# A change to a kernel

A Trainium2 kernel in Tile for eight cores. Each change is traced through the code before it is run; then its result is given, and at the end why.

## The inputs

From the reference program:

~~~python
kernel_name = 'mk_hybrid_d1_jaxref_r8_50ffb7'
~~~

The reference program's inputs, by name, type and shape, before any split over the cores:

~~~text
L0_attn_a_x: bfloat16 [16, 256, 128]
L0_attn_a_Wq: bfloat16 [128, 128]
L0_attn_a_Wk: bfloat16 [128, 128]
L0_attn_a_Wv: bfloat16 [128, 128]
L0_attn_a_Wo: bfloat16 [128, 128]
L0_attn_a_bo: bfloat16 [128]
L0_attn_a_rel_emb: bfloat16 [32, 16]
L0_attn_b_Wq: bfloat16 [128, 1024]
L0_attn_b_Wkv: bfloat16 [128, 2048]
L0_attn_b_Wout: bfloat16 [1024, 128]
L0_attn_b_bout: bfloat16 [128]
L0_ffn_gate_w: bfloat16 [16, 128]
L0_ffn_Wg: bfloat16 [16, 256, 128]
L0_ffn_Wu: bfloat16 [16, 256, 128]
L0_ffn_Wd: bfloat16 [16, 128, 256]
L0_ffn_Ws_g: bfloat16 [256, 128]
L0_ffn_Ws_u: bfloat16 [256, 128]
L0_ffn_Ws_d: bfloat16 [128, 256]
~~~

## The kernel

This version passes the check below.

~~~python
import math
from contextlib import nullcontext
import ml_dtypes
import numpy as np
import concourse.bass as bass
from concourse import mybir
from concourse.ap import AP
F32 = mybir.dt.float32
BF = mybir.dt.bfloat16
FH = mybir.dt.float16
FR = mybir.dt.float32r
U32 = mybir.dt.uint32
ACTF = mybir.ActivationFunctionType
OP = mybir.AluOpType
AX = mybir.AxisListType
PSUM = bass.MemoryType.PSUM
NEG = -1.0e30
def input_shard_spec():
    return {"L0_attn_a_x": (("core_a", "core_b", "hbm"), None, None)}
def _const_arrays():
    cols = {}
    parts = []
    pos = 0
    def put(name, a):
        nonlocal pos
        full = np.zeros((128, a.shape[1]), np.float32)
        full[: a.shape[0]] = a
        cols[name] = (pos, a.shape[1])
        parts.append(full)
        pos += a.shape[1]
    put("ident", np.eye(128, dtype=np.float32))
    put("rev", np.eye(128, dtype=np.float32)[::-1])
    split = pos
    p = np.arange(128)
    put("triu", (p[:, None] <= p[None, :]).astype(np.float32))
    e = np.arange(16)
    put("wmask", np.tile((e[None, None, :] == 4 * np.arange(4)[None, :, None] + (p // 32)[:, None, None]).reshape(128, 64), (1, 1)).astype(np.float32))
    put("slot", np.tile(np.repeat(np.arange(1, 33, dtype=np.float32), 16)[None, :], (128, 1)))
    pair = (p % 32) // 2
    inv = 1.0 / 10000.0 ** (np.arange(0, 32, 2, dtype=np.float64) / 32)
    ang = np.arange(256)[None, :] * inv[pair][:, None]
    put("cos", np.cos(ang))
    put("sin", np.sin(ang) * np.where(p % 2 == 0, -1.0, 1.0)[:, None])
    n = np.arange(384) - 127
    nn = np.maximum(n, 1).astype(np.float32)
    large = 16 + (np.log(nn / np.float32(16)).astype(np.float32) / np.float32(math.log(8.0)) * np.float32(16)).astype(np.int32)
    bucket = np.where(n < 16, np.maximum(n, 0), np.minimum(large, 31))
    oh = np.zeros((33, 384), np.float32)
    for m in range(384):
        if n[m] >= 0:
            oh[bucket[m], m] = 1.0
        else:
            oh[32, m] = NEG
    return np.concatenate(parts, axis=1).astype(ml_dtypes.bfloat16), cols, split, oh.astype(ml_dtypes.bfloat16)
def chain(*gens):
    for g in gens:
        yield from g
def drive(*streams):
    todo = [[t, n, g] for n, (t, g) in enumerate(streams)]
    while todo:
        cur = min(todo, key=lambda e: (e[0], e[1]))
        try:
            cur[0] += next(cur[2])
        except StopIteration:
            todo.remove(cur)
class Gen:
    def __init__(self, tc, ins, outs, pools):
        self.tc, self.nc, self.ins, self.outs = tc, tc.nc, ins, outs
        self.per, self.wk, self.sm, self.ps2, self.ps1, ps0 = pools
        bank = ps0.tile([128, 512], F32, name="bank")
        self.misc = [bank[:, 128 * b : 128 * b + 128] for b in range(2)]
    def mm(self, *a, **k):
        self.last_mm = self.nc.tensor.matmul(*a, **k).ins
        return self.last_mm
    def cst(self, name, rows=128):
        o, w = self.cols[name]
        return self.ct[0:rows, o : o + w]
    def setup(self):
        nc, per, ins = self.nc, self.per, self.ins
        arr, self.cols, cut, buck = _const_arrays()
        xb = per.tile([128, 4, 128], BF, name="xb")
        xs = ins["L0_attn_a_x"][:].rearrange("b (s p) d -> p b s d", p=128)
        self.ct = per.tile([128, arr.shape[1]], BF, name="ct")
        tab = nc.inline_tensor(arr, name="cst_tab")
        btab = nc.inline_tensor(buck, name="cst_bucket")
        bk = per.tile([33, 384], BF, name="bk")
        rel = per.tile([33, 16], BF, name="rel")
        nc.vector.memset(rel[:], 1.0)
        wa = per.tile([128, 4, 128], BF, name="wa")
        self.wa = wa
        nc.sync.dma_start(out=bk[:], in_=btab[:])
        nc.scalar.dma_start(out=rel[0:32, :], in_=ins["L0_attn_a_rel_emb"][:])
        nc.sync.dma_start(out=xb[:, 0:2, :], in_=xs[:, 0])
        nc.sync.dma_start(out=xb[:, 2:4, :], in_=xs[:, 1])
        nc.scalar.dma_start(out=self.ct[:, 0:cut], in_=tab[:, 0:cut])
        nc.scalar.dma_start(out=wa[:, 1, :], in_=ins["L0_attn_a_Wk"][:])
        nc.scalar.dma_start(out=wa[:, 0, :], in_=ins["L0_attn_a_Wq"][:])
        nc.scalar.dma_start(out=wa[:, 2, :], in_=ins["L0_attn_a_Wv"][:])
        self.xb = xb
        self.x = [per.tile([128, 2, 128], F32, name=f"x{b}") for b in range(2)]
        self.den = per.tile([128, 136], F32, name="den")
        self.ones = per.tile([128, 128], BF, name="ones")
        nc.vector.memset(self.ones[:], 1.0)
        self.warm = per.tile([128, 512], BF, name="warm")
        nc.vector.memset(self.warm[:], 1.0)
        self.mhalf = per.tile([128, 2], F32, name="mhalf")
        nc.vector.memset(self.mhalf[:], -0.5)
        self.onesf = per.tile([32, 128], F32, name="onesf")
        nc.vector.memset(self.onesf[:], 1.0)
        self.va = []
        for b in range(2):
            v = per.tile([128, 2, 16, 18], FH, name=f"va{b}")
            nc.vector.memset(v[:], 1.0)
            self.va.append(v)
        self.wkm = per.tile([128, 4, 128], BF, name="wkm")
        nc.vector.memset(self.wkm[:], 0.0)
        for k in range(4):
            nc.vector.tensor_copy(
                self.wkm[:, k].rearrange("p (g k e) -> p g k e", g=4, k=4)[:, :, k, :],
                wa[:, 1, :].rearrange("p (g k e) -> p g k e", g=4, k=4)[:, :, k, :],
            )
        pt = self.ps1.tile([128, 512], F32, name="pj")
        self.mm(pt[0:16, 0:384], lhsT=rel[:], rhs=bk[:], start=True, stop=True)
        tb = per.tile([16, 384], BF, name="tb")
        nc.scalar.copy(tb[:], pt[0:16, 0:384])
        junk = self.ps1.tile([128, 512], F32, name="pj")
        for _ in range(8):
            self.mm(junk[:], lhsT=self.ones[:], rhs=self.warm[:], start=True, stop=True)
        scr = nc.dram_tensor("toeplitz", [16, 384], BF)
        nc.sync.dma_start(out=scr[:], in_=tb[:])
        self.tp = per.tile([128, 16, 256], BF, name="tp")
        for k in range(4):
            nc.sync.dma_start(out=self.tp[:, k:16:4, :], in_=AP(scr, 384 * k, [[1, 128], [384 * 4, 4], [1, 256]]))
        nc.sync.dma_start(out=wa[:, 3, :], in_=ins["L0_attn_a_Wo"][:])
        bias = per.tile([1, 2, 128], BF, name="bias")
        nc.sync.dma_start(out=bias[:, 0, :], in_=ins["L0_attn_a_bo"][:].rearrange("(o d) -> o d", o=1))
        nc.sync.dma_start(out=bias[:, 1, :], in_=ins["L0_attn_b_bout"][:].rearrange("(o d) -> o d", o=1))
        self.bias = bias
        def transposed(name, src, rows, cols):
            t = per.tile([128, cols // 128, rows], BF, name=name)
            nc.sync.dma_start_transpose(out=t[:], in_=src)
            return t
        nc.sync.dma_start(out=self.ct[:, cut:], in_=tab[:, cut:])
        self.gwT = transposed("gwT", ins["L0_ffn_gate_w"][:], 16, 128)
        self.wsg = transposed("wsg", ins["L0_ffn_Ws_g"][:], 256, 128)
        self.wsu = transposed("wsu", ins["L0_ffn_Ws_u"][:], 256, 128)
        self.wg = transposed("wg", ins["L0_ffn_Wg"][:].rearrange("e f d -> (e f) d"), 4096, 128)
        self.wu = transposed("wu", ins["L0_ffn_Wu"][:].rearrange("e f d -> (e f) d"), 4096, 128)
        self.wsd = transposed("wsd", ins["L0_ffn_Ws_d"][:], 128, 256)
        self.wd = transposed("wd", ins["L0_ffn_Wd"][:].rearrange("e d f -> (e d) f"), 2048, 256)
        wq = per.tile([128, 1024], BF, name="wq")
        nc.sync.dma_start(out=wq[:], in_=ins["L0_attn_b_Wq"][:])
        wkv = per.tile([128, 2048], BF, name="wkv")
        nc.sync.dma_start(out=wkv[:], in_=ins["L0_attn_b_Wkv"][:])
        self.wo = per.tile([128, 8, 128], BF, name="wo")
        nc.sync.dma_start(out=self.wo[:], in_=ins["L0_attn_b_Wout"][:].rearrange("(c p) d -> p c d", p=128))
        self.wqk = (wq, wkv)
        self.wv = wkv
    def consts_a(self):
        nc, per = self.nc, self.per
        self.identf = per.tile([128, 128], F32, name="identf")
        nc.vector.tensor_copy(self.identf[:], self.cst("ident"))
    def consts_late(self):
        nc, per = self.nc, self.per
        self.woa = per.tile([128, 128], F32, name="woa")
        nc.gpsimd.tensor_copy(self.woa[:], self.wa[:, 3, :])
        self.identh = per.tile([128, 128], FH, name="identh")
        nc.gpsimd.tensor_copy(self.identh[:], self.cst("ident"))
        self.gwf = per.tile([128, 16], F32, name="gwf")
        self.mean = per.tile([128, 128], BF, name="mean")
        nc.gpsimd.memset(self.mean[:], 1.0 / 128)
    def gate_weights(self):
        nc = self.nc
        with self.tc.issue_after(self.mark):
            pt = self.ps1.tile([128, 512], F32, name="pj")
            self.mm(pt[:, 0:16], lhsT=self.mean[:], rhs=self.gwT[:, 0, :], start=True, stop=True)
        nc.vector.tensor_tensor(self.gwf[:], self.gwT[:, 0, :], pt[:, 0:16], OP.subtract)
    def rope_weights(self):
        nc, per = self.nc, self.per
        self.wrot = per.tile([128, 2, 3, 512], BF, name="wrot")
        with self.tc.issue_after(self.rs_mark):
            self.rope_copies()
    def rope_copies(self):
        nc = self.nc
        for i, w in enumerate(self.wqk):
            w4 = w[:, 0:1024].rearrange("p (h v r two) -> p h v r two", h=16, v=2, two=2)
            o = self.wrot[:, i].rearrange("p v (h r two) -> p v h r two", h=16, two=2)
            nc.gpsimd.tensor_copy(o[:, 0], w4[:, :, 0])
            nc.gpsimd.tensor_copy(o[:, 1, :, :, 0], w4[:, :, 0, :, 1])
            nc.gpsimd.tensor_copy(o[:, 1, :, :, 1], w4[:, :, 0, :, 0])
            nc.gpsimd.tensor_copy(o[:, 2], w4[:, :, 1])
    def load_x(self, b):
        self.nc.vector.tensor_copy(self.x[b][:], self.xb[:, 2 * b : 2 * b + 2, :])
    def stats(self, b, mult=1.0):
        nc, sm = self.nc, self.sm
        x = self.x[b]
        st = sm.tile([128, 2, 6], F32, name="st")
        mv = sm.tile([128, 2, 2], F32, name="mv")
        for s in range(2):
            d = nc.vector.bn_stats(out=st[:, s, :], in_=x[:, s, :])
        for s in range(2):
            d = nc.vector.bn_aggr(out=mv[:, s, :], in_=st[:, s, :])
        ve = sm.tile([128, 2], F32, name="ve")
        nc.vector.tensor_scalar(ve[:], mv[:, :, 1], scalar1=1e-5, scalar2=mult, op0=OP.add, op1=OP.mult)
        rs = sm.tile([128, 2], F32, name="rs")
        d = nc.gpsimd.tensor_tensor(rs[:], ve[:], self.mhalf[:], OP.pow)
        return mv, rs
    def norm(self, b, dtype, mult=1.0, eng=None, st=None):
        nc, wk = self.nc, self.wk
        x = self.x[b]
        mv, rs = st or self.stats(b, mult)
        xn = wk.tile([128, 2, 128], dtype, name="xn" if dtype == F32 else "xnh")
        for s in range(2):
            (eng or nc.vector).tensor_scalar(xn[:, s, :], x[:, s, :], scalar1=mv[:, s, 0:1], scalar2=rs[:, s : s + 1], op0=OP.subtract, op1=OP.mult)
        return xn
    def flip(self, xn):
        pt = self.ps1.tile([128, 512], F32, name="pj")
        for s in range(2):
            self.nc.tensor.transpose(pt[:, s * 128 : s * 128 + 128], in_=xn[:, s, :], identity=self.identf[:])
        return pt[:, 0:256]
    def transpose_to(self, dst, srcs, copy, dtype=BF):
        pt = self.ps1.tile([128, 1024], dtype, name="pj")
        n = len(srcs) * 128
        for i, s in enumerate(srcs):
            self.nc.tensor.transpose(pt[:, i * 128 : i * 128 + 128], in_=s, identity=self.identh[:] if dtype == FH else self.cst("ident"))
        copy(dst, pt[:, 0:n])
    def row_max_neg(self, mx):
        nc = self.nc
        nm = self.sm.tile([128, 2, 16], BF, name="nm")
        nc.vector.tensor_scalar(nm[:], mx[:], scalar1=-1.0, scalar2=None, op0=OP.mult)
        pt = self.ps1.tile([128, 1024], BF, name="pj")
        for qt in range(2):
            nc.tensor.transpose(pt[0:16, qt * 128 : qt * 128 + 128], in_=nm[:, qt, :], identity=self.cst("ident"))
        o = self.wk.tile([128, 256], BF, name="nmT")
        nc.vector.memset(o[:], 0.0)
        nc.vector.tensor_copy(o[0:16, :], pt[0:16, 0:256])
        return o
    def pick(self, h):
        return self.cst("ident")[:, h : h + 1].to_broadcast([128, 128])
    def check(self, flag):
        nc, sm = self.nc, self.sm
        cl = self.wk.tile([128, 136], F32, name="cl", tag="den")
        nc.vector.tensor_scalar(cl[:, 0:64], self.den[:, 0:64], scalar1=1e-25, scalar2=1e3, op0=OP.max, op1=OP.min)
        nc.vector.tensor_scalar(cl[:, 64:136], self.den[:, 64:136], scalar1=1e-25, scalar2=1e25, op0=OP.max, op1=OP.min)
        nc.vector.tensor_tensor(cl[:], cl[:], self.den[:], OP.not_equal)
        bad = sm.tile([128, 1], BF, name="bad")
        nc.vector.tensor_reduce(out=bad[:], in_=cl[:], axis=AX.X, op=OP.max)
        pt = self.ps1.tile([128, 512], F32, name="pj")
        self.mm(pt[0:1, 0:1], lhsT=bad[:], rhs=self.ones[:, 0:1], start=True, stop=True)
        nc.vector.tensor_copy(flag, pt[0:1, 0:1])
    def bias_a(self, sc, h0, mark=None):
        nc = self.nc
        rev = self.cst("rev")
        with self.tc.issue_after(mark) if mark else nullcontext():
            for gg in range(2):
                h = h0 + 4 * gg
                self.mm(sc[:, gg, 0:256], lhsT=rev, rhs=self.tp[:, h, :], start=True, stop=False, skip_group_check=True)
                self.mm(sc[:, gg, 256:384], lhsT=rev, rhs=self.tp[:, h, 0:128], start=False, stop=False, skip_group_check=True)
    def attn_a(self, b, safe):
        nc, wk, sm = self.nc, self.wk, self.sm
        x, va = self.x[b], self.va[b]
        xT = self.flip(self.norm(b, F32, mult=8 ** 0.5))
        hi = wk.tile([128, 256], BF, name="hi")
        lo = wk.tile([128, 256], BF, name="lo")
        nc.scalar.copy(hi[:], xT)
        nc.vector.tensor_tensor(lo[:], xT, hi[:], OP.subtract)
        hl = (hi, lo)
        yield 3.5
        pq = self.ps1.tile([128, 512], F32, name="pj")
        for k in range(2):
            self.mm(pq[:, 0:256], lhsT=self.wa[:, 0, :], rhs=hl[k][:], start=k == 0, stop=k == 1)
        qT = wk.tile([128, 256], FR, name="qT")
        nc.vector.tensor_copy(qT[:], pq[:, 0:256])
        pk = self.ps2.tile([128, 4, 256], F32, name="sc")
        for t in range(4):
            for k in range(2):
                last = self.mm(pk[:, t, :], lhsT=self.wkm[:, t, :], rhs=hl[k][:], start=k == 0, stop=k == 1)
        self.mark = last
        pv = self.ps1.tile([128, 512], F32, name="pj")
        for s in range(2):
            for kk in range(2):
                self.mm(pv[:, s * 128 : s * 128 + 128], lhsT=hl[kk][:, s * 128 : s * 128 + 128], rhs=self.wa[:, 2, :], start=kk == 0, stop=kk == 1)
        pv4 = pv[:, 0:256].rearrange("p (s h e) -> p s h e", s=2, h=16)
        nc.scalar.activation(va[:, :, :, 0:8], pv4, ACTF.Copy, scale=8 ** 0.25)
        nc.vector.scalar_tensor_tensor(out=va[:, :, :, 8:16], in0=pv4, scalar=8 ** 0.25, in1=va[:, :, :, 0:8], op0=OP.mult, op1=OP.subtract)
        km = wk.tile([128, 4, 256], FR, name="km")
        for half in range(2):
            nc.scalar.copy(km[:, 2 * half : 2 * half + 2], pk[:, 2 * half : 2 * half + 2])
        yield 2.0
        rev = self.cst("rev")
        nmT = None
        if safe:
            mx = sm.tile([128, 2, 16], F32, name="mx")
            for qt in range(2):
                nk = 128 * (qt + 1)
                for k in range(4):
                    for gp in range(2):
                        sc = self.ps2.tile([128, 2, 512], F32, name="sc")
                        for gg in range(2):
                            g = 2 * gp + gg
                            h = 4 * g + k
                            for kt in range(qt + 1):
                                o = (qt - kt) * 128
                                self.mm(sc[:, gg, kt * 128 : kt * 128 + 128], lhsT=self.tp[:, h, o : o + 128], rhs=rev, start=True, stop=False, skip_group_check=True)
                                self.mm(sc[:, gg, kt * 128 : kt * 128 + 128], lhsT=qT[32 * g : 32 * g + 32, qt * 128 : qt * 128 + 128], rhs=km[32 * g : 32 * g + 32, k, kt * 128 : kt * 128 + 128], start=False, stop=True, skip_group_check=True)
                        h0 = 8 * gp + k
                        nc.vector.tensor_reduce(out=mx[:, qt, h0 : h0 + 5 : 4], in_=sc[:, :, 0:nk], axis=AX.X, op=OP.max)
            nmT = self.row_max_neg(mx)
        pT = wk.tile([128, 16, 384], FH, name="pTa", tag="pT")
        av = []
        def weigh(k, gp):
            if not av:
                av.extend(self.ps1.tile([128, 512], F32, name="pj") for _ in range(2))
            for h in (8 * gp + k, 8 * gp + k + 4):
                for qt in range(2):
                    for kt in range(qt + 1):
                        o = qt * 128 if kt == 0 else 256
                        self.mm(av[qt][:, h * 18 : h * 18 + 17], lhsT=pT[:, h, o : o + 128], rhs=va[:, kt, h, 0:17], start=kt == 0, stop=kt == qt, skip_group_check=True)
        for k in range(4):
            for gp in range(2):
                sc = self.ps2.tile([128, 2, 512], F32, name="sc")
                h0 = 8 * gp + k
                if k == 0:
                    self.bias_a(sc, h0, self.mark)
                else:
                    self.bias_a(sc, h0)
                for gg in range(2):
                    h = h0 + 4 * gg
                    if safe:
                        self.mm(sc[:, gg, 0:256], lhsT=self.pick(h), rhs=nmT[:], start=False, stop=False, skip_group_check=True)
                        self.mm(sc[:, gg, 256:384], lhsT=self.pick(h), rhs=nmT[:, 128:256], start=False, stop=False, skip_group_check=True)
                for kt in range(2):
                    for gg in range(2):
                        r = 32 * (2 * gp + gg)
                        o = sc[:, gg, 0:256] if kt == 0 else sc[:, gg, 256:384]
                        last = self.mm(o, lhsT=km[r : r + 32, k, kt * 128 : kt * 128 + 128], rhs=qT[r : r + 32, kt * 128 : 256], start=False, stop=kt == 1, skip_group_check=True)
                nc.scalar.activation(pT[:, h0 : h0 + 5 : 4, :], sc[:, :, 0:384], ACTF.Exp)
                self.mark = last
                if (k, gp) != (0, 0):
                    weigh(k if gp else k - 1, 1 - gp)
                yield 0.9
        rl = self.den[:, b * 32 : b * 32 + 32].rearrange("p (q h o) -> p q h o", q=2, o=1)
        at = wk.tile([128, 2, 128], F32, name="at")
        weigh(3, 1)
        for qt in range(2):
            av4 = av[qt][:, 0:288].rearrange("p (h e) -> p h e", e=18)
            nc.vector.reciprocal(rl[:, qt], av4[:, :, 16:17])
            a4 = at[:, qt].rearrange("p (h e) -> p h e", e=8)
            nc.vector.tensor_reduce(out=a4, in_=av4[:, :, 0:16].rearrange("p h (k e) -> p h e k", k=2), axis=AX.X, op=OP.add)
            nc.vector.tensor_tensor(a4, a4, rl[:, qt].to_broadcast([128, 16, 8]), OP.mult)
            yield 0.9
        aTp = self.flip(at)
        aT = wk.tile([128, 256], F32, name="aT")
        nc.scalar.copy(aT[:], aTp)
        po = self.ps1.tile([128, 512], F32, name="pj")
        for s in range(2):
            self.mm(po[:, s * 128 : s * 128 + 128], lhsT=aT[:, s * 128 : s * 128 + 128], rhs=self.woa[:], start=True, stop=False)
            self.mm(po[:, s * 128 : s * 128 + 128], lhsT=self.ones[0:1, :], rhs=self.bias[:, 0, :], start=False, stop=True)
        nc.vector.tensor_tensor(x[:].rearrange("p s d -> p (s d)"), x[:].rearrange("p s d -> p (s d)"), po[:, 0:256], OP.add)
        yield 1.5
    def attn_b(self, b, safe, after=None):
        nc, wk, sm = self.nc, self.wk, self.sm
        x = self.x[b]
        xn = self.norm(b, FH)
        xt = wk.tile([128, 256], FH, name="xt")
        self.transpose_to(xt[:], [xn[:, s, :] for s in range(2)], nc.vector.tensor_copy, FH)
        yield 3.0
        o, _ = self.cols["cos"]
        cs = self.ct[:, o : o + 512]
        rot = wk.tile([128, 4, 2, 256], FH, name="rot")
        pas = wk.tile([128, 4, 2, 256], FH, name="pas")
        vb = wk.tile([128, 2, 1024], FH, name="vb")
        pT = wk.tile([128, 16, 512], BF, name="pTb", tag="pT")
        att = wk.tile([128, 2, 1024], FH, name="att")
        aT = wk.tile([128, 8, 256], FH, name="aTb", tag="att")
        rl = self.den[:, 64 + b * 32 : 96 + b * 32].rearrange("p (q h o) -> p q h o", q=2, o=1)
        def keys(t):
            sc = self.ps2.tile([128, 2, 512], F32, name="sc")
            for i in range(2):
                for v in range(2):
                    self.mm(sc[:, i, v * 256 : v * 256 + 256], lhsT=self.wrot[:, i, v, t * 128 : t * 128 + 128], rhs=xt[:], start=True, stop=True)
            pp = self.ps1.tile([128, 512], F32, name="pj")
            for i in range(2):
                self.mm(pp[:, i * 256 : i * 256 + 256], lhsT=self.wrot[:, i, 2, t * 128 : t * 128 + 128], rhs=xt[:], start=True, stop=True)
            tmp = wk.tile([128, 2, 512], FH, name="tmp")
            nc.vector.tensor_tensor(tmp[:], sc[:], cs.unsqueeze(1).to_broadcast([128, 2, 512]), OP.mult)
            nc.vector.tensor_tensor(rot[:, t, :, :], tmp[:, :, 0:256], tmp[:, :, 256:512], OP.add)
            nc.scalar.copy(pas[:, t].rearrange("p i q -> p (i q)"), pp[:])
        def scores(t):
            scs = [self.ps2.tile([128, 2, 512], F32, name="sc") for _ in range(2)]
            for kt in range(2):
                for i, src in enumerate((pas, rot)):
                    for hh in range(4):
                        r = 32 * hh
                        self.mm(scs[hh // 2][:, hh % 2, kt * 256 : kt * 256 + 256], lhsT=src[r : r + 32, t, 1, kt * 128 : kt * 128 + 128], rhs=src[r : r + 32, t, 0, :], start=i == 0, stop=i == 1 and not safe, skip_group_check=True)
            for j, sc in enumerate(scs):
                hp = 2 * t + j
                if safe:
                    for kt in range(2):
                        for hh in range(2):
                            self.mm(sc[:, hh, kt * 256 : kt * 256 + 256], lhsT=self.pick(2 * hp + hh), rhs=nmT[:], start=False, stop=True, skip_group_check=True)
                nc.scalar.activation(pT[:, 2 * hp : 2 * hp + 2, :], sc[:], ACTF.Exp, scale=0.125)
        def values(c):
            for s in range(2):
                pv = self.ps1.tile([128, 512], F32, name="pj")
                self.mm(pv[:], lhsT=xt[:, s * 128 : s * 128 + 128], rhs=self.wv[:, 1024 + c * 512 : 1536 + c * 512], start=True, stop=True)
                (nc.scalar.copy if s == 0 else nc.vector.tensor_copy)(vb[:, s, c * 512 : c * 512 + 512], pv[:])
        def weigh(qt, c):
            av = self.ps1.tile([128, 512], F32, name="pj")
            for hh in range(8):
                h = 8 * c + hh
                for kt in range(2):
                    self.mm(av[:, hh * 64 : hh * 64 + 64], lhsT=pT[:, h, kt * 256 + qt * 128 : kt * 256 + qt * 128 + 128], rhs=vb[:, kt, h * 64 : h * 64 + 64], start=kt == 0, stop=kt == 1, skip_group_check=True)
            nc.vector.tensor_tensor(att[:, qt, c * 512 : c * 512 + 512].rearrange("p (h e) -> p h e", e=64), av[:].rearrange("p (h e) -> p h e", e=64), rl[:, qt, 8 * c : 8 * c + 8, :].to_broadcast([128, 8, 64]), OP.mult)
        def sums(c):
            lp = self.misc[b][:, 100:116]
            for qt in range(2):
                for hh in range(8):
                    for kt in range(2):
                        self.mm(lp[:, qt * 8 + hh : qt * 8 + hh + 1], lhsT=pT[:, 8 * c + hh, kt * 256 + qt * 128 : kt * 256 + qt * 128 + 128], rhs=self.ones[:, 0:1], start=kt == 0, stop=kt == 1, skip_group_check=True)
            nc.vector.reciprocal(rl[:, :, 8 * c : 8 * c + 8, 0], lp[:, 0:16].rearrange("p (q h) -> p q h", q=2))
        def turn(qt, c):
            self.transpose_to(aT[:, 4 * c : 4 * c + 4, qt * 128 : qt * 128 + 128], [att[:, qt, (4 * c + i) * 128 : (4 * c + i) * 128 + 128] for i in range(4)], nc.scalar.copy, FH)
        nmT = None
        if safe:
            for t in range(4):
                keys(t)
            mx = sm.tile([128, 2, 16], F32, name="mx")
            for qt in range(2):
                for hp in range(8):
                    sc = self.ps2.tile([128, 2, 512], F32, name="sc")
                    for hh in range(2):
                        h = 2 * hp + hh
                        t, r = h // 4, 32 * (h % 4)
                        for i, src in enumerate((rot, pas)):
                            self.mm(sc[:, hh, 0:256], lhsT=src[r : r + 32, t, 0, qt * 128 : qt * 128 + 128], rhs=src[r : r + 32, t, 1, :], start=i == 0, stop=i == 1, skip_group_check=True)
                    nc.vector.tensor_reduce(out=mx[:, qt, 2 * hp : 2 * hp + 2], in_=sc[:, :, 0:256], axis=AX.X, op=OP.max)
            nmT = self.row_max_neg(mx)
        else:
            keys(0)
            yield 1.7
        for t in range(4):
            if t < 3 and not safe:
                keys(t + 1)
                yield 0.4
            scores(t)
            yield 0.9
            if t < 2:
                values(t)
            yield 0.9
            if t == 2:
                sums(0)
                weigh(0, 0)
                yield 0.3
                weigh(1, 0)
                yield 0.3
            if t == 3:
                turn(0, 0)
                turn(1, 0)
        sums(1)
        if after:
            after()
        yield 0.8
        for qt in range(2):
            weigh(qt, 1)
            yield 0.8
            turn(qt, 1)
            yield 0.5
        po = self.ps1.tile([128, 2, 128], F32, name="pj")
        for s in range(2):
            for h in range(2):
                self.mm(po[64 * h : 64 * h + 64, s, :], lhsT=self.identf[:, s:128:2], rhs=x[:, h, :], start=True, stop=False, skip_group_check=True, tile_position=(0, 64 * h))
            for c in range(8):
                self.mm(po[:, s, :], lhsT=aT[:, c, s:256:2], rhs=self.wo[:, c, :], start=False, stop=False, skip_group_check=True)
            self.mm(po[:, s, :], lhsT=self.ones[0:1, :], rhs=self.bias[:, 1, :], start=False, stop=True, skip_group_check=True)
        nc.vector.tensor_copy(x[:], po[:])
        yield 1.5
    def front(self, b, n, safe):
        nc, wk, sm = self.nc, self.wk, self.sm
        x = self.x[b]
        pt = self.flip(x)
        xtf = wk.tile([128, 256], F32, name="xtf")
        nc.scalar.copy(xtf[:], pt)
        mv, rs = self.stats(b)
        pl = self.misc[b]
        for s in range(2):
            self.mm(pl[:, s * 16 : s * 16 + 16], lhsT=xtf[:, s * 128 : s * 128 + 128], rhs=self.gwf[:], start=True, stop=True)
        lg = pl[:, 0:32].rearrange("p (s e) -> p s e", s=2)
        xn = self.norm(b, FH, st=(mv, rs), eng=nc.gpsimd)
        if b == 0:
            self.ex = sm.tile([128, 2, 2, 16], F32, name="ex")
            self.xn = [None, None]
        ex = self.ex[:, :, b]
        self.xn[b] = xn
        k = 128 + 4 * n + b
        if safe:
            mx = sm.tile([128, 2, 1], F32, name="lmx")
            nc.vector.tensor_reduce(out=mx[:, :, 0], in_=lg, axis=AX.X, op=OP.max)
            nc.vector.tensor_tensor(ex, lg, mx[:].to_broadcast([128, 2, 16]), OP.subtract)
            lg = ex
        for s in range(2):
            nc.scalar.activation(ex[:, s], lg[:, s], ACTF.Exp, scale=rs[:, s : s + 1], accum_out=self.den[:, k + 2 * s : k + 2 * s + 1])
        yield 3.0
    def route(self, n, after=None):
        nc, wk, sm = self.nc, self.wk, self.sm
        k = 128 + 4 * n
        rsu = sm.tile([128, 4, 1], F32, name="rsu")
        nc.vector.reciprocal(rsu[:, :, 0], self.den[:, k : k + 4])
        pr = sm.tile([128, 2, 32], F32, name="pr")
        nc.vector.tensor_tensor(pr[:].rearrange("p s (b e) -> p (s b) e", b=2), self.ex[:].rearrange("p s b e -> p (s b) e"), rsu[:].to_broadcast([128, 4, 16]), OP.mult)
        prh = sm.tile([128, 2, 32], FH, name="prh")
        self.rs_mark = nc.gpsimd.tensor_copy(prh[:], pr[:]).ins
        if after:
            after()
        pt = self.ps1.tile([128, 512], F32, name="pj")
        for s in range(2):
            nc.tensor.transpose(pt[0:32, s * 128 : s * 128 + 128], in_=pr[:, s, :], identity=self.identf[:])
        vals = sm.tile([32, 32], F32, name="vals")
        cur = pt[0:32, 0:256]
        for r in range(4):
            v8 = vals[:, 8 * r : 8 * r + 8]
            nc.vector.max(out=v8, in_=cur)
            if r < 3:
                nxt = wk.tile([32, 256], F32, name=f"tk{r}", tag="tk")
                nc.vector.match_replace(out=nxt[:], in_to_replace=v8, in_values=cur, imm_value=-1.0)
                cur = nxt[:]
        dg = sm.tile([32, 32], F32, name="dg")
        nc.vector.tensor_scalar(dg[:], self.identf[0:32, 0:32], scalar1=vals[:, 31:32], scalar2=None, op0=OP.mult)
        pm = self.misc[0][:, 32:64]
        self.mm(pm, lhsT=self.onesf[:], rhs=dg[:], start=True, stop=True)
        ms = sm.tile([128, 2, 32], BF, name="ms")
        nc.vector.tensor_tensor(ms[:], pr[:], pm.unsqueeze(1).to_broadcast([128, 2, 32]), OP.is_ge)
        pp = self.misc[1][:, 32:96]
        self.mm(pp[:, 0:32], lhsT=self.cst("triu"), rhs=ms[:, 0, :], start=True, stop=True)
        self.mm(pp[:, 32:64], lhsT=self.ones[:], rhs=ms[:, 0, :], start=True, stop=False)
        self.mm(pp[:, 32:64], lhsT=self.cst("triu"), rhs=ms[:, 1, :], start=False, stop=True)
        ps = sm.tile([128, 2, 32], BF, name="ps")
        nc.vector.tensor_tensor(ps[:], pp.rearrange("p (s e) -> p s e", s=2), ms[:], OP.mult)
        self.ps, self.prh = ps, prh
    def expert(self, b, out=None):
        nc, wk, sm = self.nc, self.wk, self.sm
        x, xn = self.x[b], self.xn[b]
        ps, prh = self.ps[:, :, 16 * b : 16 * b + 16], self.prh[:, :, 16 * b : 16 * b + 16]
        xt = wk.tile([128, 256], FH, name="xt")
        self.transpose_to(xt[:], [xn[:, s, :] for s in range(2)], nc.scalar.copy, FH)
        oh = wk.tile([128, 2, 32, 16], BF, name="oh")
        sl = self.cst("slot").rearrange("p (c e) -> p c e", e=16)
        for s in range(2):
            d = nc.vector.tensor_tensor(oh[:, s], ps[:, s, :].unsqueeze(1).to_broadcast([128, 32, 16]), sl, OP.is_equal)
        pg = self.ps1.tile([128, 512], F32, name="pj")
        for s in range(2):
            self.mm(pg[:], lhsT=xn[:, s, :], rhs=oh[:, s].rearrange("p c e -> p (c e)"), start=s == 0, stop=s == 1)
        xg = wk.tile([128, 16, 32], FH, name="xg")
        nc.scalar.copy(xg[:], pg[:].rearrange("p (c e) -> p e c", e=16))
        pw = self.misc[b][:, 96:100]
        for g in range(4):
            for s in range(2):
                for j in range(4):
                    e = 4 * g + j
                    self.mm(pw[32 * j : 32 * j + 32, g : g + 1], lhsT=oh[:, s, :, e], rhs=prh[:, s, e : e + 1], start=s == 0, stop=s == 1, skip_group_check=True, tile_position=(0, 32 * j))
        iw = sm.tile([128, 4], F32, name="iw")
        nc.vector.tensor_copy(iw[:], pw[:, 0:4])
        yield 2.0
        def pair(ws, rhs_of, n_e, name):
            a = self.ps1.tile([128, 512], F32, name="pj")
            u = self.ps1.tile([128, 512], F32, name="pj")
            for o, w in ((a, ws[0]), (u, ws[1])):
                for col, lhs, rhs, wd in rhs_of(w):
                    self.mm(o[:, col : col + wd], lhsT=lhs, rhs=rhs, start=True, stop=True)
            gl = wk.tile([128, 512], FH, name="gl")
            nc.scalar.activation(gl[:], a[:], ACTF.Gelu)
            return gl, u
        hs = wk.tile([128, 512], FH, name="hs")
        gl, u = pair((self.wsg, self.wsu), lambda w: [(f * 256, w[:, 0, f * 128 : f * 128 + 128], xt[:], 256) for f in range(2)], 0, "s")
        nc.vector.tensor_tensor(hs[:], gl[:], u[:], OP.mult)
        hT = wk.tile([128, 2, 512], FH, name="hT")
        for c in range(2):
            gl, u = pair((self.wg, self.wu), lambda w: [((e % 8) * 64 + f * 32, w[:, 0, e * 256 + f * 128 : e * 256 + f * 128 + 128], xg[:, e, :], 32) for e in range(8 * c, 8 * c + 8) for f in range(2)], 8, "r")
            nc.vector.tensor_tensor(hT[:, c, :], gl[:], u[:], OP.mult)
            if c == 0:
                ohT = wk.tile([128, 2, 4, 128], BF, name="ohT")
                pt = self.ps1.tile([128, 2, 4, 128], BF, name="pj")
                for s in range(2):
                    for g in range(4):
                        for j in range(4):
                            nc.tensor.transpose(pt[32 * j : 32 * j + 32, s, g, :], in_=oh[:, s, :, 4 * g + j], identity=self.cst("ident"), tile_position=(0, 32 * j))
                nc.scalar.copy(ohT[:], pt[:])
        yield 4.5
        eo = wk.tile([128, 4, 128], FH, name="eo")
        for c in range(2):
            pe = self.ps1.tile([128, 2, 128], F32, name="pj")
            for gi in range(2):
                g = 2 * c + gi
                for f in range(2):
                    for j in range(4):
                        e = 4 * g + j
                        o = (e % 8) * 64 + f * 32
                        self.mm(pe[32 * j : 32 * j + 32, gi, :], lhsT=hT[:, c, o : o + 32], rhs=self.wd[:, f, e * 128 : e * 128 + 128], start=f == 0, stop=f == 1, skip_group_check=True, tile_position=(0, 32 * j))
            nc.vector.tensor_tensor(eo[:, 2 * c : 2 * c + 2, :], pe[:], iw[:, 2 * c : 2 * c + 2].unsqueeze(2).to_broadcast([128, 2, 128]), OP.mult)
        yield 2.0
        py = self.ps1.tile([128, 512], F32, name="pj")
        for s in range(2):
            o = py[:, s * 128 : s * 128 + 128]
            for f in range(2):
                self.mm(o, lhsT=hs[:, f * 256 + s * 128 : f * 256 + s * 128 + 128], rhs=self.wsd[:, f, :], start=f == 0, stop=False)
            for g in range(4):
                self.mm(o, lhsT=ohT[:, s, g, :], rhs=eo[:, g, :], start=False, stop=g == 3)
        dst = x[:].rearrange("p s d -> p (s d)") if out is None else out
        nc.vector.tensor_tensor(dst, x[:].rearrange("p s d -> p (s d)"), py[:, 0:256], OP.add)
        yield 1.5
def kernel(tc, ins, outs):
    nc = tc.nc
    with (
        tc.tile_pool(name="per", bufs=1) as per,
        tc.tile_pool(name="wk", bufs=2) as wk,
        tc.tile_pool(name="sm", bufs=4) as sm,
        tc.tile_pool(name="ps2", bufs=2, space=PSUM) as ps2,
        tc.tile_pool(name="ps1", bufs=3, space=PSUM) as ps1,
        tc.tile_pool(name="ps0", bufs=1, space=PSUM) as ps0,
    ):
        g = Gen(tc, ins, outs, (per, wk, sm, ps2, ps1, ps0))
        mine = [per.tile([128, 256], BF, name=f"mine{b}") for b in range(2)]
        every = [per.tile([128, 8, 256], BF, name=f"every{b}") for b in range(2)]
        flag = per.tile([1, 1], mybir.dt.int32, name="flag")
        groups = [list(range(8))]
        o = outs[0][:].rearrange("(r b) (p s) d -> b p r (s d)", r=8, s=2)
        def gather(b):
            with tc.collective(replica_groups=groups, shared_outs=[every[b][:]], sems=1) as cc:
                (recv,) = cc.sems
                cc.remote_dma_broadcast_einops(every[b][:], mine[b][:], remote_sem=recv, repeat="R p f -> S p R f")
                cc.wait_inc(recv, 16, acquire=[every[b][:]])
            for k in range(2):
                (nc.sync, nc.scalar)[k].dma_start(out=o[b][:, 4 * k : 4 * k + 4], in_=every[b][:, 4 * k : 4 * k + 4])
        def pre(b):
            yield from g.attn_a(b, False)
            if b == 0:
                g.gate_weights()
            yield from g.front(b, 0, False)
        def mid(b):
            yield from g.expert(b)
            yield from g.attn_b(b, False, after=ready)
            yield from g.front(b, 1, False)
        seen = []
        def ready():
            seen.append(1)
            if len(seen) == 3:
                g.check(flag[:])
        with tc.manual_schedule(engines={mybir.EngineType.SP}):
            g.setup()
            g.consts_a()
            g.load_x(0)
            g.load_x(1)
            g.consts_late()
            drive((0.0, pre(0)), (4.0, pre(1)))
            g.route(0)
            g.rope_weights()
            drive((0.0, mid(0)), (4.0, mid(1)))
            g.route(1, after=ready)
            drive((0.0, g.expert(0, mine[0][:])), (4.0, g.expert(1, mine[1][:])))
        bad = nc.values_load(flag[:], min_val=0, max_val=128)
        with tc.If(bad != 0):
            g.load_x(0)
            g.load_x(1)
            drive((0.0, chain(g.attn_a(0, True), g.attn_a(1, True), g.front(0, 0, True), g.front(1, 0, True))))
            g.route(0)
            drive((0.0, chain(g.expert(0), g.expert(1), g.attn_b(0, True), g.attn_b(1, True), g.front(0, 1, True), g.front(1, 1, True))))
            g.route(1)
            drive((0.0, chain(g.expert(0, mine[0][:]), g.expert(1, mine[1][:]))))
        gather(0)
        gather(1)
~~~

## The check

Each version is built for the chip and then run in the instruction-level simulator with its race detector on. The run must end, and the outputs must be finite and agree with the reference within bounds. A version can fail by a data race, a semaphore race, a deadlock, NaN or inf, wrong values, a read of memory that it has not written, or a refusal by the build. The simulator fills memory that was never written with NaN and refuses most reads of bytes that still belong to an earlier tile. Tile gives a tile its slot at its first write; tiles of one tag take their slots in the order in which the code first writes them, while other ready work may be reordered; a deadlock over slots is found when the kernel is built. The race detector takes semaphore waits and drains, with what follows from them, as order. Queue order serves between TensorE's matmuls and transposes, except in the row-tile case below; on another engine it does not order a compute instruction's write after an earlier compute instruction's read, whatever the distance. It also counts as data races, when nothing orders them, two engines on one PSUM bank and 32-partition quadrant, reads included; two matmuls from different row tiles of one tiling mode into one bank and quadrant; and two Pool instructions in which different Q7 cores both read or both write the same 16 partitions, the cores being counted from each operand's start partition. A wait on an engine's compute instruction covers its earlier compute instructions. Most reads of SBUF or PSUM bytes last written under another tensor's name are refused, padding included.

## Change 1, to the kernel above

~~~diff
--- before.py
+++ after.py
@@ -645,7 +645,7 @@
             seen.append(1)
             if len(seen) == 3:
                 g.check(flag[:])
-        with tc.manual_schedule(engines={mybir.EngineType.SP}):
+        with tc.manual_schedule(engines={mybir.EngineType.SP, mybir.EngineType.DVE}):
             g.setup()
             g.consts_a()
             g.load_x(0)
~~~

### Trace

1. The diff has one hunk, in `kernel`. `tc.manual_schedule(engines={mybir.EngineType.SP})` gains `mybir.EngineType.DVE`. No tile, tag, shape, bank, index or explicit wait is altered. What moves is how VectorE instructions inside the `with` are placed: they lose the scheduler's reordering and stay in the order the code traces them, as SP's already do. The body of `manual_schedule` is not printed; its name and its use for SP's loads carry that reading. PE, ACT and Pool remain free to be reordered.

2. Question: can VectorE in traced order wait on something only a later VectorE instruction releases? That needs a tag with more tiles live in traced order than it has slots. `drive` sets the traced order, so its segments are run by hand.

3. First `drive`, tag `pj`, `bufs=3`. Stream 0's score steps start at 5.5, 6.4, ..., 11.8, and its two `av` tiles are first written at 6.4. Stream 1 writes its own `av` pair at 10.4, while stream 0's `nc.vector.reciprocal(rl[:, qt], ...)` is traced at 12.7 and 13.6. Four tiles then want three slots: stream 1's second `av` waits for stream 0's first. The blocked writers are TensorE matmuls, which may be passed by stream 0's `weigh`. No VectorE instruction is traced between 10.4 and 12.7, because that part of the loop has only matmuls and ACT's `Exp`. Stream 1's VectorE reads of `av` come from 16.7 on, after stream 0's releases. This one closes.

4. Other `pj` and `sc` tiles in `expert`, `keys`, `scores`, `values`, `turn` and `front` are written and last read within one segment, so traced order frees them before the next stream's segment. `pT` has one tile per stream against two slots. These close too.

5. Tag `att`, pool `wk`, `bufs=2`. `att = wk.tile([128, 2, 1024], FH, name="att")` and `aT = wk.tile([128, 8, 256], FH, name="aTb", tag="att")` share it, so each stream needs two slots. Writers: `att` by VectorE in `weigh`, `aT` by ACT in `turn`.

6. Times for `mid(0)`. `expert` yields 2.0, 4.5, 2.0 and 1.5, so `attn_b` starts at 10.0; 3.0 leads to 13.0 and `keys(0)` with 1.7 to 14.7. Each of t = 0, 1, 2 costs 0.4 + 0.9 + 0.9 = 2.2, reaching 21.3. There `weigh(0, 0)` first writes `att`; `weigh(1, 0)` is at 21.6. For t = 3, 21.9 plus 1.8 gives 23.7, where `turn(0, 0)` first writes `aT`. After `sums(1)` and 0.8: `weigh(0, 1)` at 24.5, `turn(0, 1)` at 25.3, `weigh(1, 1)` at 25.8, `turn(1, 1)` at 26.6, the projection reading `aT` at 27.1.

7. `mid(1)` is the same list plus 4.0. Its `weigh(0, 0)`, first writing its `att`, falls at 25.3, and its `weigh(1, 0)` at 25.6. The traced VectorE order is therefore: stream 0 `weigh(0, 1)`, stream 1 `weigh(0, 0)`, stream 1 `weigh(1, 0)`, stream 0 `weigh(1, 1)`. A half-unit margin separates 25.3 from 25.8, so float rounding does not change it.

8. At stream 1's `weigh(0, 0)` both slots belong to stream 0's `att` and `aT`. The `att` slot is freed only after the transposes of `turn(1, 1)`, which read `att[:, 1, ...]` written by stream 0's VectorE multiply in `weigh(1, 1)`. The `aT` slot is freed only after the projection, which needs `turn(1, 1)` as well. That multiply stands behind the blocked one on VectorE.

9. With free scheduling, stream 0's `weigh(1, 1)` could pass the blocked write, which is how the two slots sufficed. Held to traced order, VectorE waits for a slot whose release depends on VectorE's own later instruction. No other engine can break that cycle.

10. Weighing: no access, operand or size is new, so races, values and space give nothing to rank above this. The cycle is met on every schedule if VectorE is held to traced order, and slot allocation at build would find it. The residual doubt is only the unprinted meaning of `manual_schedule`. The forecast is a slot deadlock on tag `att`.

Verdict before the run: it deadlocks (chance of passing: 7 in 100).

### Result

The version deadlocked.

~~~text
concourse.bass_interp.DeadlockException: Deadlock detected!
Tile att_1227 (needed by I-1609, InstTensorTensor from kernel.py::414) is waiting for a slot of tag 'att' (without tag= or offset=, a tile's tag is its name) of pool 'wk' (bufs=2); all of that tag's slots are held by aTb_1142, att_1141.
If the tiles on a line above must be live at the same time, raise bufs= for their tag or give some of them another tag.
Core 0, ins I-1633, InstTensorTensor from kernel.py::414 deadlocked waiting for instruction I-1609, InstTensorTensor from kernel.py::414 to start in instruction I-1633
Core 0, ins I-1651, InstTensorTensor from kernel.py::414 deadlocked waiting for instruction I-1633, InstTensorTensor from kernel.py::414 to start in instruction I-1651
Core 0, ins I-1673, InstMatmult from kernel.py::225 deadlocked waiting for instruction I-1651, InstTensorTensor from kernel.py::414 to complete in instruction I-1673
Core 0, ins I-1674, InstMatmult from kernel.py::225 deadlocked waiting for instruction I-1651, InstTensorTensor from kernel.py::414 to complete in instruction I-1674
Core 0, ins I-1674, InstMatmult from kernel.py::225 deadlocked waiting for instruction I-1673, InstMatmult from kernel.py::225 to start in instruction I-1674
Core 0, ins I-1675, InstMatmult from kernel.py::225 deadlocked waiting for instruction I-1673, InstMatmult from kernel.py::225 to start in instruction I-1675
Core 0, ins I-1676, InstMatmult from kernel.py::225 deadlocked waiting for i
~~~

## Trying a fix

Steps 5 to 9 found this: att_1227 is stream 1's att, refused because aTb_1142 and att_1141 hold both slots; I-1609, I-1633 and I-1651 are the blocked VectorE multiplies. Three tiles live together need three slots; a tag of its own for aTb supplies four.

~~~diff
--- before.py
+++ after.py
@@ -373,5 +373,5 @@
         pT = wk.tile([128, 16, 512], BF, name="pTb", tag="pT")
         att = wk.tile([128, 2, 1024], FH, name="att")
-        aT = wk.tile([128, 8, 256], FH, name="aTb", tag="att")
+        aT = wk.tile([128, 8, 256], FH, name="aTb")
         rl = self.den[:, 64 + b * 32 : 96 + b * 32].rearrange("p (q h o) -> p q h o", q=2, o=1)
         def keys(t):
~~~

Tags att and aTb then have two slots each for two streams, so no VectorE write waits on a later one. The new slots add 8 KiB per partition; the printed tiles total about 192 KiB, so roughly 200 of the usable 208 KiB would be taken. Padding could narrow that. The four av tiles of tag pj remain above three slots, but only TensorE waits there. A hidden second cycle or race is the smaller risk. Chance of passing: 87 in 100.

The patched version passed the check.

The run confirms that a separate tag for `aTb` ends the wait with VectorE still listed in `manual_schedule`; the patched version was not run on a chip. The patch cures the fault for the check and adds no order. It gives up 8 KiB per partition, since `att` and `aTb` now have two slots each. Another place to mend is the 4.0 start of `mid(1)`: a start above 5.8 would trace its `att` after stream 0's projection. That version was not run.

## Why change 1 failed

A first write that waits for a slot holds back every later instruction of an engine kept in traced order, so the slot's release must not depend on one of them. The message's start-to-start waits show that order on VectorE; the body of `manual_schedule` is not printed. Before the change the list named SP alone, and stream 0's `weigh(1, 1)` could pass the blocked write.

On a chip. The build stops while the instructions are being ordered, so no program exists and nothing reaches a chip.

The trace in hindsight. The forecast was right. Steps 6 to 9 decided it, and a recount of the yields agrees with their times. Step 3 holds as well: the segments between 10.4 and 12.7 contain only matmuls and ACT's `Exp`, and the passing run of the patched version, which leaves tag `pj` alone, bears out that the `av` tiles close. Step 1 read the ordering rule from the name of `manual_schedule` and its use for SP; the start-to-start waits in the message settle that doubt.

To carry over. When an engine is added to `manual_schedule`, run the `drive` yields and check each tag shared by the streams: an instruction of that engine that makes a first write needing a slot, or waits for another engine's such write, must not be traced ahead of that engine's own instruction on which the slot's release depends.
